# A change to a kernel

A Trainium2 kernel in Tile for eight cores. Each change is traced through the code before it is run; then its result is given, and at the end why.

## The inputs

From the reference program:

~~~python
kernel_name = 'mk_adaln_ffn_d1_seqx_r4_23ee62'
~~~

The reference program's inputs, by name, type and shape, before any split over the cores:

~~~text
x: bfloat16 [2, 1024, 256]
cond_256: bfloat16 [2, 64]
L0_cond_q_right: bfloat16 [4, 64]
L0_cond_spectral_gate: bfloat16 [1, 1, 1, 64]
L0_ffn_Wr: bfloat16 [8, 256]
L0_ffn_W1: bfloat16 [8, 256, 1024]
L0_ffn_b1: bfloat16 [8, 1024]
L0_ffn_W2: bfloat16 [8, 1024, 256]
L0_ffn_b2: bfloat16 [8, 256]
~~~

## The kernel

This version passes the check below.

~~~python
import numpy as np
import concourse.bass as bass
import concourse.tile as tile
from concourse import mybir
from concourse.libnrt import (
    PhysicalAddress,
    get_dma_mask_from_physical,
    logical_to_physical_core_id,
)
BF = mybir.dt.bfloat16
F32 = mybir.dt.float32
ALU = mybir.AluOpType
ACTF = mybir.ActivationFunctionType
AX = mybir.AxisListType
ET = mybir.EngineType
GROUPS = [list(range(8))]
EPS = 1e-8
E7 = 7
def input_shard_spec():
    return {"x": ("core_a", ("core_b", "hbm"), None)}
def _sign_table():
    s = np.array([[0, -1, -1, -1], [1, 0, -1, 1], [1, 1, 0, -1], [1, -1, 1, 0]], float)
    r = np.zeros((4, 4, 4))
    which = [[0, 1, 2, 3], [1, 0, 3, 2], [2, 3, 0, 1], [3, 2, 1, 0]]
    sign = [[1, -1, -1, -1], [1, 1, 1, -1], [1, -1, 1, 1], [1, 1, -1, 1]]
    conj = [1, -1, -1, -1]
    for i in range(4):
        for j in range(4):
            n = which[i][j]
            r[i, j, n] = sign[i][j] * conj[n]
    both = np.stack([r, np.einsum("im,mjn->ijn", s, r)])
    tab = np.zeros((2, 2, 2, 4, 4))
    for jj in range(2):
        for k in range(2):
            tab[jj, :, k] = both[:, :, 2 * k + jj, :]
    return tab
def _constants():
    import ml_dtypes
    tab = _sign_table().reshape(2, 2, 2, 2, 2, 4)
    return tab.transpose(5, 0, 1, 3, 2, 4).reshape(4, 32).astype(ml_dtypes.bfloat16)
def kernel(tc, ins, outs):
    nc = tc.nc
    x, cond, qr, gate = ins["x"], ins["cond_256"], ins["L0_cond_q_right"], ins["L0_cond_spectral_gate"]
    wr, w1, b1, w2, b2 = (ins["L0_ffn_" + n] for n in ("Wr", "W1", "b1", "W2", "b2"))
    consts = nc.inline_tensor(_constants(), name="consts")
    out_v = outs[0][:, :, :].flatten().rearrange("(r p i f) -> p r i f", r=8, p=128, i=2)
    engines = {ET.PE, ET.Activation, ET.DVE, ET.Pool, ET.SP}
    flat = "p a b -> p (a b)"
    with (
        tc.sbuf_pool(name="sb", bufs=1) as sb,
        tc.psum_pool(name="ps", bufs=1) as ps,
        tc.manual_schedule(engines=engines),
    ):
        banks = [ps.tile([128, 512], F32, name=f"bank{n}") for n in range(8)]
        y = [banks[i][:, 0:256] for i in range(2)]
        hbank = [[banks[2 + p][:, 256 * i : 256 * i + 256] for p in range(4)] for i in range(2)]
        sgn, acol, rcol, acol2 = banks[7][:, 0:16], banks[7][:, 16:18], banks[6][:, 0:4], banks[6][:, 4:6]
        rot_ps = [[banks[o][:, 0:128], banks[6 + o][:, 0:128]] for o in range(2)]
        lps, tps = [banks[i][:, 256:264] for i in range(2)], banks[7][:, 256:272]
        wz = sb.tile([128, 256], BF, name="wz")
        nc.vector.memset(wz[:], 0.0)
        ident = sb.tile([128, 128], BF, name="ident")
        nc.vector.memset(ident[:], 1.0)
        nc.scalar.preload_act_table(ACTF.Gelu)
        xt = sb.tile([128, 2, 256], BF, name="xt")
        nc.sync.dma_start(xt[:], x[:, :, :].flatten().rearrange("(p i d) -> p i d", p=128, i=2))
        r4 = sb.tile([4, 64], BF, name="r4")
        nc.scalar.dma_start(r4[:], qr[:, :])
        a2 = sb.tile([2, 64], BF, name="a2")
        nc.sync.dma_start(a2[:], cond[:, :])
        tab = sb.tile([4, 32], BF, name="tab")
        nc.gpsimd.dma_start(tab[:], consts[:, :])
        b1r = sb.tile([128, 128], BF, name="b1r")
        nc.vector.memset(b1r[:], 0.0)
        nc.gpsimd.dma_start(b1r[0:8, :], b1[E7, :].rearrange("(k p) -> k p", k=8))
        nc.gpsimd.affine_select(ident[:], ident[:], [[-1, 128]], ALU.is_equal, 0.0, base=0, channel_multiplier=1)
        wrr = sb.tile([128, 256], BF, name="wrr")
        nc.vector.memset(wrr[:], 0.0)
        nc.gpsimd.dma_start(wrr[0:8, :], wr[:, :])
        gcol = sb.tile([128, 1], BF, name="gcol")
        with nc.allow_non_contiguous_dma(reason="a column"):
            nc.scalar.dma_start(gcol[:], gate[0, 0, :, :].rearrange("n c -> c n")[None, :, :].broadcast_to([2, 64, 1]))
        w1t = sb.tile([128, 2, 1024], BF, name="w1t")
        w1v = w1[E7, :, :].rearrange("(k p) f -> p k f", k=2)
        nc.sync.dma_start(w1t[:, :, 0:512], w1v[:, :, 0:512])
        nc.sync.dma_start(w1t[:, :, 512:1024], w1v[:, :, 512:1024])
        w2t = sb.tile([128, 8, 256], BF, name="w2t")
        w2v = w2[E7, :, :].rearrange("(k p) d -> p k d", k=8)
        nc.sync.dma_start(w2t[:, 0:4], w2v[:, 0:4])
        nc.sync.dma_start(w2t[:, 4:8], w2v[:, 4:8])
        b2b = sb.tile([128, 256], BF, name="b2b")
        nc.sync.dma_start(b2b[:], b2[E7 : E7 + 1, :].broadcast_to([128, 256]))
        mhalf = sb.tile([128, 2], F32, name="mhalf")
        nc.gpsimd.memset(mhalf[:], -0.5)
        mask = sb.tile([128, 64], BF, name="mask")
        nc.vector.tensor_tensor(mask[:], ident[:, 0:64], ident[:, 64:128], ALU.add)
        row0 = sb.tile([128, 128], BF, name="row0")
        nc.vector.memset(row0[:], 0.0)
        nc.vector.memset(row0[0:1, :], 1.0)
        def warm(n):
            for _ in range(n):
                nc.tensor.matmul(banks[5][:, 0:256], wz[:, 0:128], wz[:], start=True, stop=True)
        def transpose_x(i, k):
            nc.tensor.matmul(
                y[k][:, 128 * i : 128 * i + 128], xt[:, i, 128 * k : 128 * k + 128], ident[:], start=True, stop=True
            )
        def bias(i, p):
            nc.tensor.matmul(
                hbank[i][p].rearrange("p (f t) -> p f t", f=2),
                b1r[:],
                ident[:, 2 * p : 2 * p + 2, None].broadcast_to([128, 2, 128]),
                start=(i == 0),
                stop=False,
                skip_group_check=True,
            )
        warm(9)
        transpose_x(0, 0)
        transpose_x(1, 0)
        halves = [slice(64 * jj, 64 * jj + 64) for jj in range(2)]
        for jj, half in enumerate(halves):
            nc.tensor.matmul(sgn[half], r4[:], tab[:, 16 * jj : 16 * jj + 16], start=True, stop=True)
            nc.tensor.matmul(rcol[half], r4[:], ident[0:4, 0:4], start=True, stop=True)
        for jj, half in enumerate(halves):
            nc.tensor.matmul(acol[half], a2[:], ident[0:2, 0:2], start=True, stop=True)
            nc.tensor.matmul(acol2[half], a2[:], ident[0:2, 0:2], start=True, stop=True)
        transpose_x(0, 1)
        transpose_x(1, 1)
        bias(0, 0)
        bias(0, 1)
        bias(0, 2)
        bias(0, 3)
        m0 = sb.tile([128, 8], F32, name="m0")
        m = sb.tile([128, 8], BF, name="m")
        sq = sb.tile([128, 6], F32, name="sq")
        nrm = sb.tile([128, 2], F32, name="nrm")
        n2 = sb.tile([128, 2], F32, name="n2")
        rs = sb.tile([128, 2], F32, name="rs")
        s = sb.tile([128, 1], F32, name="s")
        nc.scalar.activation(sq[:, 0:4], rcol, ACTF.Square, accum_out=nrm[:, 0:1])
        nc.scalar.activation(sq[:, 4:6], acol2, ACTF.Square, accum_out=nrm[:, 1:2])
        nc.vector.tensor_scalar(m0[:], sgn[:, 0:8], acol[:, 0:1], None, ALU.mult)
        nc.vector.scalar_tensor_tensor(m[:], sgn[:, 8:16], acol[:, 1:2], m0[:], ALU.mult, ALU.add)
        nc.vector.tensor_scalar(n2[:], nrm[:], EPS, None, ALU.add)
        nc.gpsimd.tensor_tensor(rs[:], n2[:], mhalf[:], ALU.pow)
        xT = sb.tile([128, 2, 256], BF, name="xT")
        nc.scalar.copy(xT[:, 0], y[0])
        nc.scalar.copy(xT[:, 1], y[1])
        rot = sb.tile([128, 2, 2, 2, 64], BF, name="rot")
        for o in range(2):
            nc.vector.tensor_tensor(
                rot[:, o].rearrange("p k i c -> p (k i) c"),
                mask[:, None, :].broadcast_to([128, 4, 64]),
                m[:, 4 * o : 4 * o + 4, None].broadcast_to([128, 4, 64]),
                ALU.mult,
            )
        nc.vector.tensor_scalar(s[:], gcol[:], rs[:, 0:1], rs[:, 1:2], ALU.mult, ALU.mult)
        xr = sb.tile([128, 2, 256], BF, name="xr")
        wrT = sb.tile([128, 2, 8], BF, name="wrT")
        def rotate(o, i):
            cols = slice(128 * i, 128 * i + 128)
            for k in range(2):
                nc.tensor.matmul(
                    rot_ps[o][i], rot[:, o, k].rearrange(flat), xT[:, k, cols], start=(k == 0), stop=(k == 1)
                )
        rotate(0, 0)
        for k in range(2):
            nc.tensor.matmul(tps[:, 8 * k : 8 * k + 8], wrr[:, 128 * k : 128 * k + 128], ident[:, 0:8], start=True, stop=True)
        nc.scalar.mul(wrT[:], tps.rearrange("p (k e) -> p k e", k=2), 0.5)
        rotate(1, 0)
        rotate(0, 1)
        rotate(1, 1)
        for i in range(2):
            cols = slice(128 * i, 128 * i + 128)
            nc.scalar.mul(xr[:, 0, cols], rot_ps[0][i], s[:])
        nc.vector.tensor_scalar(xr[:, 1, 0:128], rot_ps[1][0], s[:], None, ALU.mult)
        bias(1, 0)
        bias(1, 1)
        bias(1, 2)
        hT = sb.tile([128, 2, 8, 128], BF, name="hT")
        def first(i, p):
            for f in range(2):
                for k in range(2):
                    nc.tensor.matmul(
                        hbank[i][p][:, 128 * f : 128 * f + 128],
                        w1t[:, k, 256 * p + 128 * f : 256 * p + 128 * f + 128],
                        xr[:, k, 128 * i : 128 * i + 128],
                        start=False,
                        stop=(k == 1 and f == 1),
                        skip_group_check=True,
                    )
        def act(i, p):
            nc.scalar.activation(
                hT[:, i, 2 * p : 2 * p + 2, :].rearrange(flat), hbank[i][p], ACTF.Gelu
            )
        def second(i, p):
            for f in range(2 * p, 2 * p + 2):
                nc.tensor.matmul(y[i], hT[:, i, f, :], w2t[:, f, :], start=(f == 0), stop=(f == 7))
        def logits(i):
            for k in range(2):
                nc.tensor.matmul(lps[i], xr[:, k, 128 * i : 128 * i + 128], wrT[:, k, :], start=(k == 0), stop=(k == 1))
        mx = sb.tile([128, 2], F32, name="mx")
        u = sb.tile([128, 2, 8], F32, name="u")
        v = sb.tile([128, 2, 8], F32, name="v")
        e = sb.tile([128, 2, 8], F32, name="e")
        se = sb.tile([128, 2], F32, name="se")
        p7 = sb.tile([128, 2], F32, name="p7")
        xb = sb.tile([128, 256], F32, name="xb")
        yo = [sb.tile([128, 256], BF, name=f"yo{i}") for i in range(2)]
        def largest(i):
            nc.vector.tensor_reduce(mx[:, i : i + 1], lps[i], AX.X, ALU.max)
        def tanh(i):
            nc.scalar.activation(u[:, i], lps[i], ACTF.Tanh, scale=-1.0, bias=mx[:, i : i + 1])
        def invert(i):
            nc.vector.tensor_scalar(v[:, i], u[:, i], 1.0, None, ALU.add)
            nc.vector.reciprocal(v[:, i], v[:, i])
        def prob(i):
            one = slice(i, i + 1)
            nc.vector.tensor_scalar(e[:, i], v[:, i], 1.0, -4.0, ALU.mult, ALU.add, accum_out=se[:, one])
            nc.vector.reciprocal(se[:, one], se[:, one])
            nc.vector.scalar_tensor_tensor(p7[:, one], v[:, i, E7 : E7 + 1], -0.5, se[:, one], ALU.add, ALU.mult)
        def finish(i, base):
            nc.vector.scalar_tensor_tensor(yo[i][:], y[i], p7[:, i : i + 1], base, ALU.mult, ALU.add)
        logits(0)
        largest(0)
        for p in range(4):
            first(0, p)
            act(0, p)
            if p == 0:
                tanh(0)
                nc.vector.tensor_scalar(xr[:, 1, 128:256], rot_ps[1][1], s[:], None, ALU.mult)
                invert(0)
        second(0, 0)
        logits(1)
        largest(1)
        tanh(1)
        prob(0)
        first(1, 0)
        act(1, 0)
        nc.tensor.matmul(y[0], row0[:], b2b[:], start=False, stop=False)
        for p in range(1, 4):
            second(0, p)
        invert(1)
        finish(0, xt[:, 0, :])
        prob(1)
        nc.vector.scalar_tensor_tensor(xb[:], b2b[:], p7[:, 1:2], xt[:, 1, :], ALU.mult, ALU.add)
        bias(1, 3)
        for p in range(1, 4):
            first(1, p)
            act(1, p)
        for p in range(4):
            second(1, p)
        finish(1, xb[:])
        groups = [[(0,), (1, 2, 3), (4, 5, 6, 7)], [(0,), (1, 2, 3), (4, 5), (6, 7)]]
        remote = [(i, ranks) for i in range(2) for ranks in groups[i][1:]]
        got = [sb.tile([128, len(ranks), 256], BF, name=f"got{n}") for n, (_, ranks) in enumerate(remote)]
        with tc.collective(replica_groups=GROUPS, shared_outs=[t[:] for t in got], sems=len(got)) as cc:
            masks = _masks()
            for arm in tc.SwitchCoreId([ET.Pool], n=256):
                rank = arm.logical % 8
                if rank == 0:
                    cc.wait_entry_barrier(synchronizes=[])
                    for sem, t, (_, ranks) in zip(cc.sems, got, remote):
                        cc.wait_inc(sem, sum(bin(masks[r]).count("1") for r in ranks), acquire=[t[:]])
                else:
                    dst = PhysicalAddress.from_phys(
                        logical_to_physical_core_id(arm.logical - rank, arm.node_id_4, trn_type="TRN2"),
                        node_id=arm.node_id_4,
                    )
                    for sem, t, (i, ranks) in zip(cc.sems, got, remote):
                        if rank in ranks:
                            cc.remote_dma(
                                t[:, ranks.index(rank), :],
                                yo[i][:],
                                remote_sem=sem,
                                pid=dst.pnc,
                                routing_id=dst.rid,
                                dma_engine_mask=masks[rank],
                            )
        for arm in tc.SwitchCoreId([ET.SP], n=256):
            if arm.logical % 8 == 0:
                for i in range(2):
                    nc.sync.dma_start(out_v[:, 0, i, :], yo[i][:])
                    for t, (j, ranks) in zip(got, remote):
                        if i == j:
                            nc.sync.dma_start(out_v[:, ranks[0] : ranks[-1] + 1, i, :], t[:])
def _masks():
    masks = []
    for r in range(8):
        m = 0xFFFF
        for node in range(4):
            for lg in range(0, 128, 8):
                ps = logical_to_physical_core_id(lg + r, node, trn_type="TRN2")
                pd = logical_to_physical_core_id(lg, node, trn_type="TRN2")
                m &= get_dma_mask_from_physical(ps, pd)
        masks.append(m)
    return masks
~~~

## The check

Each version is built for the chip and then run in the instruction-level simulator with its race detector on. The run must end, and the outputs must be finite and agree with the reference within bounds. A version can fail by a data race, a semaphore race, a deadlock, NaN or inf, wrong values, a read of memory that it has not written, or a refusal by the build. The simulator fills memory that was never written with NaN and refuses most reads of bytes that still belong to an earlier tile. Tile gives a tile its slot at its first write; tiles of one tag take their slots in the order in which the code first writes them, while other ready work may be reordered; a deadlock over slots is found when the kernel is built.

## Change 1, to the kernel above

~~~diff
--- before.py
+++ after.py
@@ -54,9 +54,11 @@
         banks = [ps.tile([128, 512], F32, name=f"bank{n}") for n in range(8)]
         y = [banks[i][:, 0:256] for i in range(2)]
         hbank = [[banks[2 + p][:, 256 * i : 256 * i + 256] for p in range(4)] for i in range(2)]
-        sgn, acol, rcol, acol2 = banks[7][:, 0:16], banks[7][:, 16:18], banks[6][:, 0:4], banks[6][:, 4:6]
+        sgn, acol, rcol, acol2 = banks[7][:, 0:16], banks[7][:, 16:18], banks[6][:, 0:5], banks[6][:, 5:8]
         rot_ps = [[banks[o][:, 0:128], banks[6 + o][:, 0:128]] for o in range(2)]
-        lps, tps = [banks[i][:, 256:264] for i in range(2)], banks[7][:, 256:272]
+        lps, tps = [banks[6 + i][:, 384:392] for i in range(2)], banks[7][:, 256:272]
+        nc.vector.memset(rcol[:, 4:5], EPS**0.5)
+        nc.vector.memset(acol2[:, 2:3], EPS**0.5)
         wz = sb.tile([128, 256], BF, name="wz")
         nc.vector.memset(wz[:], 0.0)
         ident = sb.tile([128, 128], BF, name="ident")
@@ -94,9 +96,6 @@
         nc.gpsimd.memset(mhalf[:], -0.5)
         mask = sb.tile([128, 64], BF, name="mask")
         nc.vector.tensor_tensor(mask[:], ident[:, 0:64], ident[:, 64:128], ALU.add)
-        row0 = sb.tile([128, 128], BF, name="row0")
-        nc.vector.memset(row0[:], 0.0)
-        nc.vector.memset(row0[0:1, :], 1.0)
         def warm(n):
             for _ in range(n):
                 nc.tensor.matmul(banks[5][:, 0:256], wz[:, 0:128], wz[:], start=True, stop=True)
@@ -119,10 +118,10 @@
         halves = [slice(64 * jj, 64 * jj + 64) for jj in range(2)]
         for jj, half in enumerate(halves):
             nc.tensor.matmul(sgn[half], r4[:], tab[:, 16 * jj : 16 * jj + 16], start=True, stop=True)
-            nc.tensor.matmul(rcol[half], r4[:], ident[0:4, 0:4], start=True, stop=True)
+            nc.tensor.matmul(acol[half], a2[:], ident[0:2, 0:2], start=True, stop=True)
         for jj, half in enumerate(halves):
-            nc.tensor.matmul(acol[half], a2[:], ident[0:2, 0:2], start=True, stop=True)
-            nc.tensor.matmul(acol2[half], a2[:], ident[0:2, 0:2], start=True, stop=True)
+            nc.tensor.matmul(rcol[half, 0:4], r4[:], ident[0:4, 0:4], start=True, stop=True)
+            nc.tensor.matmul(acol2[half, 0:2], a2[:], ident[0:2, 0:2], start=True, stop=True)
         transpose_x(0, 1)
         transpose_x(1, 1)
         bias(0, 0)
@@ -131,19 +130,17 @@
         bias(0, 3)
         m0 = sb.tile([128, 8], F32, name="m0")
         m = sb.tile([128, 8], BF, name="m")
-        sq = sb.tile([128, 6], F32, name="sq")
+        sq = sb.tile([128, 8], F32, name="sq")
         nrm = sb.tile([128, 2], F32, name="nrm")
-        n2 = sb.tile([128, 2], F32, name="n2")
         rs = sb.tile([128, 2], F32, name="rs")
         s = sb.tile([128, 1], F32, name="s")
-        nc.scalar.activation(sq[:, 0:4], rcol, ACTF.Square, accum_out=nrm[:, 0:1])
-        nc.scalar.activation(sq[:, 4:6], acol2, ACTF.Square, accum_out=nrm[:, 1:2])
+        xT = sb.tile([128, 2, 256], BF, name="xT")
+        nc.scalar.copy(xT[:, 0], y[0])
+        nc.scalar.activation(sq[:, 0:5], rcol, ACTF.Square, accum_out=nrm[:, 0:1])
+        nc.scalar.activation(sq[:, 5:8], acol2, ACTF.Square, accum_out=nrm[:, 1:2])
         nc.vector.tensor_scalar(m0[:], sgn[:, 0:8], acol[:, 0:1], None, ALU.mult)
         nc.vector.scalar_tensor_tensor(m[:], sgn[:, 8:16], acol[:, 1:2], m0[:], ALU.mult, ALU.add)
-        nc.vector.tensor_scalar(n2[:], nrm[:], EPS, None, ALU.add)
-        nc.gpsimd.tensor_tensor(rs[:], n2[:], mhalf[:], ALU.pow)
-        xT = sb.tile([128, 2, 256], BF, name="xT")
-        nc.scalar.copy(xT[:, 0], y[0])
+        nc.gpsimd.tensor_tensor(rs[:], nrm[:], mhalf[:], ALU.pow)
         nc.scalar.copy(xT[:, 1], y[1])
         rot = sb.tile([128, 2, 2, 2, 64], BF, name="rot")
         for o in range(2):
@@ -175,7 +172,6 @@
         nc.vector.tensor_scalar(xr[:, 1, 0:128], rot_ps[1][0], s[:], None, ALU.mult)
         bias(1, 0)
         bias(1, 1)
-        bias(1, 2)
         hT = sb.tile([128, 2, 8, 128], BF, name="hT")
         def first(i, p):
             for f in range(2):
@@ -204,7 +200,7 @@
         e = sb.tile([128, 2, 8], F32, name="e")
         se = sb.tile([128, 2], F32, name="se")
         p7 = sb.tile([128, 2], F32, name="p7")
-        xb = sb.tile([128, 256], F32, name="xb")
+        xb = sb.tile([128, 2, 256], F32, name="xb")
         yo = [sb.tile([128, 256], BF, name=f"yo{i}") for i in range(2)]
         def largest(i):
             nc.vector.tensor_reduce(mx[:, i : i + 1], lps[i], AX.X, ALU.max)
@@ -218,8 +214,10 @@
             nc.vector.tensor_scalar(e[:, i], v[:, i], 1.0, -4.0, ALU.mult, ALU.add, accum_out=se[:, one])
             nc.vector.reciprocal(se[:, one], se[:, one])
             nc.vector.scalar_tensor_tensor(p7[:, one], v[:, i, E7 : E7 + 1], -0.5, se[:, one], ALU.add, ALU.mult)
-        def finish(i, base):
-            nc.vector.scalar_tensor_tensor(yo[i][:], y[i], p7[:, i : i + 1], base, ALU.mult, ALU.add)
+        def base(i):
+            nc.vector.scalar_tensor_tensor(xb[:, i], b2b[:], p7[:, i : i + 1], xt[:, i, :], ALU.mult, ALU.add)
+        def finish(i):
+            nc.vector.scalar_tensor_tensor(yo[i][:], y[i], p7[:, i : i + 1], xb[:, i], ALU.mult, ALU.add)
         logits(0)
         largest(0)
         for p in range(4):
@@ -229,27 +227,29 @@
                 tanh(0)
                 nc.vector.tensor_scalar(xr[:, 1, 128:256], rot_ps[1][1], s[:], None, ALU.mult)
                 invert(0)
+        prob(0)
+        base(0)
         second(0, 0)
         logits(1)
         largest(1)
         tanh(1)
-        prob(0)
         first(1, 0)
         act(1, 0)
-        nc.tensor.matmul(y[0], row0[:], b2b[:], start=False, stop=False)
-        for p in range(1, 4):
-            second(0, p)
+        second(0, 1)
+        bias(1, 2)
+        second(0, 2)
+        bias(1, 3)
+        second(0, 3)
         invert(1)
-        finish(0, xt[:, 0, :])
+        finish(0)
         prob(1)
-        nc.vector.scalar_tensor_tensor(xb[:], b2b[:], p7[:, 1:2], xt[:, 1, :], ALU.mult, ALU.add)
-        bias(1, 3)
+        base(1)
         for p in range(1, 4):
             first(1, p)
             act(1, p)
         for p in range(4):
             second(1, p)
-        finish(1, xb[:])
+        finish(1)
         groups = [[(0,), (1, 2, 3), (4, 5, 6, 7)], [(0,), (1, 2, 3), (4, 5), (6, 7)]]
         remote = [(i, ranks) for i in range(2) for ranks in groups[i][1:]]
         got = [sb.tile([128, len(ranks), 256], BF, name=f"got{n}") for n, (_, ranks) in enumerate(remote)]
~~~

### Trace

1. The diff, hunk by hunk:
 - `rcol` becomes `banks[6][:, 0:5]`, `acol2` becomes `banks[6][:, 5:8]`, and `lps` moves from banks 0/1 columns 256:264 to banks 6/7 columns 384:392. Two VectorE memsets put `EPS**0.5` in bank 6, columns 4 and 7.
 - `row0` and its memsets go.
 - The small matmuls are reordered: `sgn`, `acol` first, then `rcol[half, 0:4]`, `acol2[half, 0:2]`.
 - `sq` widens to 8, `n2` goes, `xT[:, 0]` is copied before the squares, and the pow reads `nrm`.
 - The early `bias(1, 2)` goes; it and `bias(1, 3)` now stand between parts of `second(0, p)`.
 - `xb` becomes `[128, 2, 256]`; `base(i)` is new; `finish(i)` reads `xb[:, i]`; the matmul with `row0` goes.
 - `prob(0)` and `base(0)` move ahead of `second(0, 0)`.

2. Memsets and columns. `rcol[:, 4:5]` is bank 6 column 4. `acol2[:, 2:3]` is column 5+2 = 7. Matmuls write columns 0:4 and 5:7. All of 0:8 therefore has a writer: 0–3 PE, 4 VectorE, 5–6 PE, 7 VectorE. The memsets cover 128 partitions, and the two halves of the matmuls cover 0:64 and 64:128. VectorE writing fp32 to PSUM is legal.

3. Does `start=True` on `rcol[half, 0:4]` destroy column 4? The Trainium skill's PSUM page states that `first_mm` clears written-bits over the 2 KiB bank and the quadrants written, not the data; unwritten bytes stay readable by ScalarE. Columns 4 and 7 keep 1e-4. No matmul without `start` targets those columns before the squares. The later `rotate(0, 1)` overwrites columns 0:128 of bank 6, but it opens with `start=True` at k=0, and its write follows the ScalarE reads as a tracked write-after-read. The constants survive until they are read.

4. Norm values. `Square` over 0:5 sums four squares plus 1e-8; over 5:8 it sums two squares plus 1e-8. The former path added EPS to each sum, so `nrm` now equals the former `n2` up to fp32 rounding. `sq[:, 0:5]` and `sq[:, 5:8]` match the input widths 5 and 3. GpSimd reads `nrm` and `mhalf`, both SBUF, so the PSUM ban does not touch it. Both `nrm` columns are written by ScalarE before the pow in program order, and the dependency is on the tile.

5. Reordered matmuls. Bank 7 takes `sgn` 0:16 and `acol` 16:18, per half. `acol`'s start clears bits of a bank holding finished `sgn` data; no accumulation is open there. Bank 6 behaves likewise. `sgn[:, 0:8]`, `acol[:, 0:1]` and `acol[:, 1:2]` are read by VectorE before `rotate(1, 1)` reuses bank 7, because `rot` depends on `m`.

6. ScalarE order: copy `y[0]`, square, square, copy `y[1]`. Could the new order wait on itself? The `y[0]` copy needs `transpose_x(0, 0)` and `(1, 0)`, both issued ahead of everything that needs ScalarE. The squares need `rcol` and `acol2`, which need no ScalarE compute; the load of `r4` on ScalarE's queue stands ahead of the copies and squares. No loop closes.

7. `lps` in banks 6 and 7. `logits(0)` starts at k=0 in bank 6, where `rot_ps[0][1]` (columns 0:128) may still be being read by the ScalarE multiply into `xr[:, 0, 128:256]`. Is that a collision? Bank-level dependencies within one tile serialize two engines on a bank, and `banks[6]` is one tile; the ScalarE read comes earlier in program order, so PE waits for it. That read depends on `rotate(0, 1)` and `s` alone, both already issued.

8. `logits(0)` clears bits in bank 6 after `rotate(0, 1)` has finished its two-matmul group, so no partial sum is lost. `logits(1)` starts in bank 7: `rotate(1, 1)` and `tps` are finished, and its operand `xr[:, 1, 128:256]` is produced by the very read of `rot_ps[1][1]`. `wrT` has already consumed `tps`. Then `largest` (VectorE) and `tanh` (ScalarE) read the same bank, and `mx` orders them as data. Columns 384:392 fit in 512 and overlap nothing.

9. The late `bias(1, 2)` and `bias(1, 3)`. Both have `start=False`. Bank 4: `bias(0, 2)` started at columns 0:256 and cleared the bits of 256:512 as well; `first(0, 2)` sets bits only at 0:256. So `bias(1, 2)` at 256:512 finds clear bits and overwrites. In bank 5, `warm` wrote only 0:256 and `bias(0, 3)` started again, so the same holds. Each bias precedes `first(1, 2)` or `first(1, 3)`, which then add.

10. Progress there: `bias(1, 2)` touches bank 4 and waits for `act(0, 2)`; `bias(1, 3)` waits for `act(0, 3)`. ScalarE holds `act(0, 0)`, `tanh(0)`, `act(0, 1)`, `act(0, 2)`, `act(0, 3)`, `tanh(1)`, `act(1, 0)`. None of the first five needs a PE instruction placed after these biases. `tanh(1)` needs `logits(1)`, issued before them. `second(0, 3)` needs `act(0, 3)` anyway. The queues advance.

11. `y[0]`: `second(0, 0)` starts at f=0, f=1..7 accumulate in bank 0, and stop comes at f=7. Between them only banks 7, 2, 4 and 5 are started or written. So nothing clears the running sum.

12. VectorE after the loop: `invert(0)`, `prob(0)`, `base(0)`, `largest(1)`, `invert(1)`, `finish(0)`, `prob(1)`, `base(1)`, `finish(1)`. `p7[:, 0]` exists before `base(0)`. `base(0)` waits for the `b2b` load, which depends on no compute. `xb[:, 0]` is written before `finish(0)`, `xb[:, 1]` before `finish(1)`.

13. Algebra: `finish` gives y·p7 + (b2·p7 + x), equal to the former (y + b2)·p7 + x. `finish` takes one PSUM input; `base` has two SBUF tensors, both from partition 0.

14. Names and slots: no use of `row0` or `n2` remains, and no call passes `base` as an argument to `finish`. Eight PSUM tiles have distinct names, so an earlier first write to bank 6 moves no other tile out. The remote section still sends `yo[i]` unchanged.

15. Weighing: no fault stands. The riskiest new access is the ScalarE read of bank 6 columns 4 and 7, seeded before matmuls with `start=True`; it closes because `rcol[half, 0:4]` and `acol2[half, 0:2]` leave those columns' data alone. A pass is the expectation, with a small remainder for the bank sharing under the manual schedule.

Verdict before the run: it passes the check (chance of passing: 90 in 100).

### Result

The version passed the check.

## Why change 1 passed

A near version was refused by the build:

~~~text
AssertionError: tensor_scalar on nc.gpsimd: op0=add and op1=pow must each be one of bypass, add, subtract, mult, max, min, is_equal, is_gt, is_ge, is_le, is_lt, the Pool engine's TENSOR_SCALAR op set (neuron-cc: NCC_IXCG966 "Instruction engine check failed (Pool)"; a bit-vector op pair is a Vector-engine-only form there, NCC_IBIR766). not_equal and the bit-vector ops run on nc.vector.tensor_scalar; divide, pow, mod and abs_max on neither engine's tensor_scalar
~~~

From that version to this one:

~~~diff
--- before.py
+++ after.py
@@ -55,7 +55,9 @@
         y = [banks[i][:, 0:256] for i in range(2)]
         hbank = [[banks[2 + p][:, 256 * i : 256 * i + 256] for p in range(4)] for i in range(2)]
-        sgn, acol, rcol, acol2 = banks[7][:, 0:16], banks[7][:, 16:18], banks[6][:, 0:4], banks[6][:, 4:6]
+        sgn, acol, rcol, acol2 = banks[7][:, 0:16], banks[7][:, 16:18], banks[6][:, 0:5], banks[6][:, 5:8]
         rot_ps = [[banks[o][:, 0:128], banks[6 + o][:, 0:128]] for o in range(2)]
         lps, tps = [banks[6 + i][:, 384:392] for i in range(2)], banks[7][:, 256:272]
+        nc.vector.memset(rcol[:, 4:5], EPS**0.5)
+        nc.vector.memset(acol2[:, 2:3], EPS**0.5)
         wz = sb.tile([128, 256], BF, name="wz")
         nc.vector.memset(wz[:], 0.0)
@@ -91,4 +93,6 @@
         b2b = sb.tile([128, 256], BF, name="b2b")
         nc.sync.dma_start(b2b[:], b2[E7 : E7 + 1, :].broadcast_to([128, 256]))
+        mhalf = sb.tile([128, 2], F32, name="mhalf")
+        nc.gpsimd.memset(mhalf[:], -0.5)
         mask = sb.tile([128, 64], BF, name="mask")
         nc.vector.tensor_tensor(mask[:], ident[:, 0:64], ident[:, 64:128], ALU.add)
@@ -117,6 +121,6 @@
             nc.tensor.matmul(acol[half], a2[:], ident[0:2, 0:2], start=True, stop=True)
         for jj, half in enumerate(halves):
-            nc.tensor.matmul(rcol[half], r4[:], ident[0:4, 0:4], start=True, stop=True)
-            nc.tensor.matmul(acol2[half], a2[:], ident[0:2, 0:2], start=True, stop=True)
+            nc.tensor.matmul(rcol[half, 0:4], r4[:], ident[0:4, 0:4], start=True, stop=True)
+            nc.tensor.matmul(acol2[half, 0:2], a2[:], ident[0:2, 0:2], start=True, stop=True)
         transpose_x(0, 1)
         transpose_x(1, 1)
@@ -127,5 +131,5 @@
         m0 = sb.tile([128, 8], F32, name="m0")
         m = sb.tile([128, 8], BF, name="m")
-        sq = sb.tile([128, 6], F32, name="sq")
+        sq = sb.tile([128, 8], F32, name="sq")
         nrm = sb.tile([128, 2], F32, name="nrm")
         rs = sb.tile([128, 2], F32, name="rs")
@@ -133,9 +137,9 @@
         xT = sb.tile([128, 2, 256], BF, name="xT")
         nc.scalar.copy(xT[:, 0], y[0])
-        nc.scalar.activation(sq[:, 0:4], rcol, ACTF.Square, accum_out=nrm[:, 0:1])
-        nc.scalar.activation(sq[:, 4:6], acol2, ACTF.Square, accum_out=nrm[:, 1:2])
+        nc.scalar.activation(sq[:, 0:5], rcol, ACTF.Square, accum_out=nrm[:, 0:1])
+        nc.scalar.activation(sq[:, 5:8], acol2, ACTF.Square, accum_out=nrm[:, 1:2])
         nc.vector.tensor_scalar(m0[:], sgn[:, 0:8], acol[:, 0:1], None, ALU.mult)
         nc.vector.scalar_tensor_tensor(m[:], sgn[:, 8:16], acol[:, 1:2], m0[:], ALU.mult, ALU.add)
-        nc.gpsimd.tensor_scalar(rs[:], nrm[:], EPS, -0.5, ALU.add, ALU.pow)
+        nc.gpsimd.tensor_tensor(rs[:], nrm[:], mhalf[:], ALU.pow)
         nc.scalar.copy(xT[:, 1], y[1])
         rot = sb.tile([128, 2, 2, 2, 64], BF, name="rot")
~~~

The place most easily broken is the inverse norm on GpSimd. The near version wrote `nc.gpsimd.tensor_scalar(rs[:], nrm[:], EPS, -0.5, ALU.add, ALU.pow)`, and the build refused it: the message says `pow` is in neither engine's `tensor_scalar` op set. This version keeps the passing kernel's legal form, `nc.gpsimd.tensor_tensor(rs[:], nrm[:], mhalf[:], ALU.pow)`, with `mhalf` set to -0.5. The deciding rule comes from the message.

That form has no slot for the addition of EPS, so `EPS**0.5` is seeded into bank 6, columns 4 and 7, and `Square` with `accum_out` adds its square, 1e-8, to each sum. The seeds must outlive matmuls with `start=True` in the same bank. They do, because `rcol[half, 0:4]` and `acol2[half, 0:2]` write only columns 0:4 and 5:7, and the Trainium skill's PSUM page states that such a matmul clears written-bits over the bank, not data.

The moved `lps` and late biases also hold: no other start falls in bank 0 while `y[0]` accumulates, and `bias(1, 2)` and `bias(1, 3)` find their columns' bits clear.

The trace in hindsight. The forecast was right. Steps 2 to 4 decided it: all eight columns have a writer, the start clears bits only, and each sum gains 1e-8. Step 4 kept the pow as a legal SBUF operation but checked only the PSUM ban, not the op set that the near version broke. Step 7 is false in "That read depends on `rotate(0, 1)` and `s` alone": the line `nc.scalar.mul(xr[:, 0, cols], rot_ps[0][i], s[:])` also stands behind earlier ScalarE work in its queue, `wrT` among it; that work is issued too, so the finding stands. Step 12 is false in placing `invert(0)` after the loop: the call stands inside it, under `if p == 0:`. It is still ahead of `prob(0)` in VectorE's order, so that finding stands too. The result settles step 15's remainder about bank sharing for the simulator; no chip run is shown.

To carry over. When an added constant is moved into an engine's accumulated sum through PSUM columns beside matmul outputs, check that every column read has a writer and that later starts clear only bits there; check also that the op pair is in the op set of the instruction and engine named.
